# A change to a kernel

A Trainium2 kernel in Tile for eight cores. Each change is traced through the code before it is run; then its result is given, and at the end why.

## The inputs

From the reference program:

~~~python
kernel_name = 'mk_seq_preln_d1_jaxref_r2_58f5d5'
~~~

The reference program's inputs, by name, type and shape, before any split over the cores:

~~~text
L0_attn_hidden_states: bfloat16 [4, 1024, 1024]
L0_attn_Wq: bfloat16 [1024, 1024]
L0_attn_bq: bfloat16 [1024]
L0_attn_Wk: bfloat16 [1024, 1024]
L0_attn_bk: bfloat16 [1024]
L0_attn_Wv: bfloat16 [1024, 1024]
L0_attn_bv: bfloat16 [1024]
L0_ffn_weight: bfloat16 [1024, 1024]
L0_ffn_scale_weight: bfloat16 [1024]
L0_ffn_bias: bfloat16 [1024]
~~~

## The kernel

This version passes the check below.

~~~python
import concourse.bass as bass
from concourse import mybir
from concourse.masks import make_identity
from concourse.libnrt import (
    PhysicalAddress,
    get_dma_mask_from_physical,
    logical_to_physical_core_id,
)
F32 = mybir.dt.float32
BF = mybir.dt.bfloat16
ALU = mybir.AluOpType
ACT = mybir.ActivationFunctionType
AX = mybir.AxisListType
GROUP = [list(range(8))]
HEADS = ("core_b", "hbm")
def input_shard_spec():
    return {
        "L0_attn_hidden_states": ("core_a", HEADS, None),
        "L0_attn_Wq": (None, HEADS),
        "L0_attn_Wk": (None, HEADS),
        "L0_attn_Wv": (None, HEADS),
        "L0_attn_bq": (HEADS,),
        "L0_attn_bk": (HEADS,),
    }
def kernel(tc, ins, outs):
    nc = tc.nc
    x = ins["L0_attn_hidden_states"]
    out = outs[0]
    P = 128
    with (
        tc.sbuf_pool(name="const", bufs=1) as cp,
        tc.sbuf_pool(name="work", bufs=1) as wp,
        tc.sbuf_pool(name="stream", bufs=3) as sp,
        tc.psum_pool(name="psum", bufs=2) as pp,
        tc.tile_pool(name="dram", bufs=1, space=bass.MemoryType.DRAM) as dp,
    ):
        def ps(tag, shape, dt, bufs):
            return pp.tile(shape, dt, name=tag, tag=tag, bufs=bufs)
        ident = cp.tile([P, P], BF, name="ident")
        make_identity(nc, ident[:])
        strip = cp.tile([P, 64], BF, name="strip")
        nc.vector.memset(strip[:], 0.0)
        for s in range(2):
            nc.vector.memset(strip[64 * s : 64 * s + 64, 31 + s : 32 + s], 1.0)
        pfx = cp.tile([32, 32], BF, name="pfx")
        nc.vector.memset(pfx[:], 0.0)
        for c in (8, 16, 24):
            nc.vector.tensor_tensor(pfx[:, c:32], pfx[:, c:32], ident[0:32, 0 : 32 - c], op=ALU.add)
        forced = cp.tile([32, 256], F32, name="forced")
        nc.vector.memset(forced[:], 0.0)
        nc.vector.memset(forced[:, 255:256], 1.0)
        nc.vector.memset(forced[0:24, 255:256], 0.0)
        nc.vector.memset(forced[0:8, 0:1], 1.0)
        iota1 = cp.tile([P, 64], BF, name="iota1")
        nc.gpsimd.iota(iota1[:], pattern=[[1, 64]], base=1, channel_multiplier=0,
                       allow_small_or_imprecise_dtypes=True)
        mhalf = cp.tile([P, 8], F32, name="mhalf")
        nc.vector.memset(mhalf[:], -0.5)
        W = {}
        for k in "qkv":
            W[k] = cp.tile([P, 8, 256], BF, name="w" + k)
        def load_w(k):
            nc.scalar.dma_start(out=W[k][:], in_=ins["L0_attn_W" + k].rearrange("(a p) c -> p a c", p=P))
        xo = [[cp.tile([P, 1024], BF, name=f"xo{p}{t}") for t in range(2)] for p in range(2)]
        for p in range(2):
            for t in range(2):
                nc.sync.dma_start(out=xo[p][t][:], in_=x[p, t * P : (t + 1) * P, :])
        load_w("q")
        brow = cp.tile([P, 2, 2], BF, name="brow")
        with nc.allow_non_contiguous_dma(reason="small bias columns"):
            nc.scalar.dma_start(out=brow[:, 0, :], in_=ins["L0_attn_bq"].rearrange("(m p) -> p m", p=P))
            nc.scalar.dma_start(out=brow[:, 1, :], in_=ins["L0_attn_bk"].rearrange("(m p) -> p m", p=P))
        bcol = cp.tile([P, 2, 2], F32, name="bcol")
        nc.vector.tensor_copy(bcol[:], brow[:])
        load_w("k")
        load_w("v")
        bvb = cp.tile([P, 1024], BF, name="bvb")
        fbb = cp.tile([P, 1024], BF, name="fbb")
        scl_b = cp.tile([P, 8], BF, name="scl_b")
        scl = cp.tile([P, 8], F32, name="scl")
        def layer_norm(src, dst):
            st = sp.tile([P, 2, 6], F32, name="st")
            for c in range(2):
                nc.vector.bn_stats(st[:, c, :], src[:, c * 512 : (c + 1) * 512])
            mv = sp.tile([P, 2], F32, name="mv")
            nc.vector.bn_aggr(mv[:], st[:])
            rs2 = sp.tile([P, 1], F32, name="rs2")
            nc.vector.tensor_scalar(mv[:, 1:2], mv[:, 1:2], 1e-5, None, op0=ALU.add)
            nc.gpsimd.tensor_tensor(rs2[:], mv[:, 1:2], mhalf[:, 0:1], op=ALU.pow)
            nc.vector.tensor_scalar(dst, src, mv[:, 0:1], rs2[:, 0:1], op0=ALU.subtract, op1=ALU.mult)
        def transpose8(src, dst3, eng):
            tp = ps("tp", [P, 8, P], BF, 2)
            for a in range(8):
                nc.tensor.transpose(tp[:, a, :], src[:, a * P : (a + 1) * P], ident[:])
            if eng == 0:
                nc.vector.tensor_copy(dst3, tp[:])
            else:
                nc.scalar.copy(dst3, tp[:])
        pts = [cp.tile([P, 8, 256], BF, name=f"pt{i}") for i in range(2)]
        for t in pts:
            nc.gpsimd.memset(t[64:128, 0, 0:128], 0.0)
            nc.gpsimd.memset(t[0:64, 0, 128:256], 0.0)
        QK = sp.tile([P, 8, 1024], BF, name="QK", tag="big", bufs=3)
        QA = QK[0:65, 0:4, :]
        KA = QK[0:65, 4:8, :]
        nc.gpsimd.memset(KA[64:65, :, :], 1.0)
        VAs = [cp.tile([P, 8, 4, 65], BF, name=f"VA{i}") for i in range(2)]
        for t in VAs:
            nc.gpsimd.memset(t[:, :, :, 64:65], 1.0)
        gblk = [cp.tile([P, P], BF, name=f"gblk{i}") for i in range(2)]
        for t in gblk:
            nc.gpsimd.memset(t[:], 0.0)
        def vkeys(j):
            return slice(j * P - 64, j * P + 64)
        def big(name):
            return sp.tile([P, 8, 1024], BF, name=name, tag="big", bufs=3)
        xnT = [None, None]
        QT = [wp.tile([P, 2, 1024], BF, name=f"QT{i}") for i in range(2)]
        KT = [wp.tile([P, 2, 1024], BF, name=f"KT{i}") for i in range(2)]
        ul = [wp.tile([P, 8, 256], BF, name=f"ul{i}") for i in range(2)]
        q2s = [None, None]
        nmx = [wp.tile([P, 4, 8], BF, name=f"nmx{i}") for i in range(2)]
        def group(arm):
            root = arm.logical - arm.logical % 4
            return arm.logical % 4, [logical_to_physical_core_id(root + d) for d in range(4)]
        def ports(src, dst):
            return get_dma_mask_from_physical(src, dst)
        def spread(sem, dst, pieces, acquire):
            for arm in tc.SwitchCoreId([mybir.EngineType.Pool], n=128):
                r, peers = group(arm)
                me = int(arm) % 128
                for d in range(4):
                    pa = PhysicalAddress.from_phys(peers[d])
                    tcc.remote_dma(dst(r), pieces(d), remote_sem=sem, pid=pa.pnc, routing_id=pa.rid,
                                   dma_engine_mask=ports(me, peers[d]))
                tcc.wait_inc(sem, sum(bin(ports(q, me)).count("1") for q in peers), acquire=[acquire])
        xns = {}
        def ln_own(p, t):
            xn = sp.tile([P, 1024], BF, name="xn", tag="xn", bufs=2)
            layer_norm(xo[p][t][:], xn[:])
            xns[p, t] = xn
        def share_x(p, t):
            stg = sp.tile([P, 8, P], BF, name="stg", tag="stg", bufs=2)
            transpose8(xns[p, t][:], stg[:], 1)
            spread(xsem[2 * p + t], lambda r: xnT[p][:, 2 * r + t, :, :], lambda d: stg[:], xnT[p][:])
        def proj(p, k, bi, dst, halves=(0, 1)):
            for n in halves:
                for m in range(2):
                    acc = ps("mm", [P, 512], F32, 2)
                    for a in range(8):
                        nc.tensor.matmul(acc[:].rearrange("p (b q) -> p b q", q=P), W[k][:, a, m * P : (m + 1) * P],
                                         xnT[p][:, 4 * n : 4 * n + 4, a, :], start=a == 0, stop=a == 7)
                    d = slice(n * 512, (n + 1) * 512)
                    nc.scalar.activation(dst[:, m, d], acc[:], ACT.Identity, bias=bcol[:, bi, m : m + 1])
                    if k == "q":
                        nc.scalar.activation(q2s[p][:, m, d], acc[:], ACT.Square, bias=bcol[:, bi, m : m + 1])
                    yield
        def alloc_q2(p):
            q2s[p] = sp.tile([P, 2, 1024], BF, name="q2", tag="t4", bufs=3)
        def do_q(p, halves=(0, 1)):
            return proj(p, "q", 0, QT[p], halves)
        def qa(p):
            for s in range(2):
                nc.sync.dma_start(out=QA[0:64, s::2, :], in_=QT[p][64 * s : 64 * s + 64, :, :])
        def do_k(p):
            return proj(p, "k", 1, KT[p])
        def ka(p):
            for s in range(2):
                nc.sync.dma_start(out=KA[0:64, s::2, :], in_=KT[p][64 * s : 64 * s + 64, :, :])
        def do_v(p):
            for j in range(8):
                acc = ps("mm", [P, 512], F32, 2)
                for a in range(8):
                    for s in range(2):
                        blk = (7 * s if j == 0 else j - 1 + s)
                        lo = 64 * s if j == 0 else 64 - 64 * s
                        nc.tensor.matmul(acc[64 * s : 64 * s + 64, 0:256], xnT[p][:, blk, a, lo : lo + 64],
                                         W["v"][:, a, :], start=a == 0, stop=a == 7)
                nc.scalar.copy(VAs[p][:, j, :, 0:64], acc[:, 0:256].rearrange("p (h d) -> p h d", d=64))
                yield
        def pass1(p):
            for m in range(2):
                for i in range(4):
                    accs = [ps("sc", [P, 512], F32, 2), ps("gs", [P, 512], F32, 2)]
                    for bb in range(2):
                        b = 2 * i + bb
                        for s in range(2):
                            q = QT[p][64 * s : 64 * s + 64, m, b * P : (b + 1) * P]
                            o = accs[s][:, bb * 256 : (bb + 1) * 256]
                            kk = KT[p][64 * s : 64 * s + 64, m, :]
                            if b == 0:
                                nc.tensor.matmul(o[:, 64:256], q, kk[:, 0:192], start=True, stop=True)
                                nc.tensor.matmul(o[:, 0:64], q, kk[:, 0:64], start=True, stop=True)
                            elif b == 7:
                                nc.tensor.matmul(o[:, 0:192], q, kk[:, 832:1024], start=True, stop=True)
                                nc.tensor.matmul(o[:, 192:256], q, kk[:, 960:1024], start=True, stop=True)
                            else:
                                nc.tensor.matmul(o, q, kk[:, b * P - 64 : b * P + 192], start=True, stop=True)
                    for s in range(2):
                        nc.vector.tensor_reduce(nmx[p][:, 2 * m + s, 2 * i : 2 * i + 2],
                                                accs[s][:].rearrange("p (b k) -> p b k", k=256),
                                                axis=AX.X, op=ALU.max, negate=True)
                    yield
                maxrow(p, m)
        def maxrow(p, m):
            tpm = ps("tp", [P, 8, P], BF, 2)
            nc.tensor.transpose(tpm[0:16, 0, :], nmx[p][:, 2 * m : 2 * m + 2, :].rearrange("p h b -> p (h b)"),
                                ident[:])
            nmT = sp.tile([16, P], BF, name="nmT", bufs=4)
            nc.vector.tensor_copy(nmT[:], tpm[0:16, 0, :])
            nmTs[p, m] = nmT
        nmTs = {}
        def put_max(p):
            for m in range(2):
                nc.sync.dma_start(out=QA[64:65, 2 * m : 2 * m + 2, :].rearrange("o h (b q) -> o (h b) q", q=P),
                                  in_=nmTs[p, m][:])
        def pass2(p):
            VA = VAs[p]
            for h in range(4):
                pt = pts[h % 2]
                for i in range(4):
                    acc = ps("sc", [P, 512], F32, 2)
                    for jj in range(2):
                        j = 2 * i + jj
                        o = acc[:, jj * 256 : (jj + 1) * 256]
                        if j == 0:
                            for s in range(2):
                                nc.tensor.matmul(o[64 * s : 64 * s + 64, s * P : (s + 1) * P],
                                                 KA[:, h, 960 * s : 960 * s + 64], QA[:, h, 896 * s : 896 * s + P],
                                                 start=True, stop=True)
                        else:
                            nc.tensor.matmul(o, KA[:, h, vkeys(j)], QA[:, h, (j - 1) * P : (j + 1) * P],
                                             start=True, stop=True)
                    if i == 0:
                        nc.scalar.activation(pt[0:64, 0, 0:128], acc[0:64, 0:128], ACT.Exp, scale=0.125)
                        nc.scalar.activation(pt[64:128, 0, 128:256], acc[64:128, 128:256], ACT.Exp, scale=0.125)
                        nc.scalar.activation(pt[:, 1, :], acc[:, 256:512], ACT.Exp, scale=0.125)
                    else:
                        nc.scalar.activation(pt[:, 2 * i : 2 * i + 2, :].rearrange("p a k -> p (a k)"), acc[:],
                                             ACT.Exp, scale=0.125)
                    if i % 2:
                        yield
                for i in range(2):
                    pvb = ps("mm", [P, 512], F32, 2)
                    pv = pvb[:, 0:260].rearrange("p (b d) -> p b d", d=65)
                    for bb in range(4):
                        b = 4 * i + bb
                        nc.tensor.matmul(pv[:, bb, :], pt[:, b, (0 if b == 0 else 128) : (128 if b == 0 else 256)],
                                         VA[:, b, h, :], start=True, stop=False)
                        j = (b + 1) % 8
                        hs = 128 if b == 7 else 0
                        nc.tensor.matmul(pv[:, bb, :], pt[:, j, hs : hs + 128], VA[:, j, h, :], start=False, stop=True)
                    rv = sp.tile([P, 4, 1], F32, name="rv")
                    nc.vector.reciprocal(rv[:], pv[:, :, 64:65])
                    nc.vector.tensor_tensor(rv[:], rv[:], nmk[:, p, 4 * i : 4 * i + 4, h], op=ALU.mult)
                    nc.vector.tensor_tensor(ul[p][:, 4 * i : 4 * i + 4, h * 64 : h * 64 + 64], pv[:, :, 0:64],
                                            rv[:].to_broadcast([P, 4, 64]), op=ALU.mult)
                    yield
        def norms():
            n2 = wp.tile([32, 256], F32, name="n2")
            acc = ps("mm", [P, 512], F32, 2)
            k = 0
            for p in range(2):
                for m in range(2):
                    for c in range(4):
                        o = 8 * c + 4 * p + 2 * m
                        nc.tensor.matmul(acc[0:32, 0:256], strip[:, 31 - o : 63 - o],
                                         q2s[p][:, m, c * 256 : (c + 1) * 256], start=k == 0, stop=k == 15)
                        k += 1
            nc.scalar.copy(n2[:], acc[0:32, 0:256])
            return n2
        cdram = dp.tile([32, 64], F32, name="cdram")
        rkT = wp.tile([P, 2, 8, 4, 1], BF, name="rkT")
        nmk = wp.tile([P, 2, 8, 4, 1], F32, name="nmk")
        def topk(n2):
            nw = [wp.tile([32, 256], F32, name=f"nw{i}") for i in range(2)]
            def rounds(src, dst):
                for r in range(8):
                    nc.vector.max(dst[:, r * 8 : r * 8 + 8], src[:])
                    if r < 7:
                        nc.vector.match_replace(nw[r % 2][:], dst[:, r * 8 : r * 8 + 8], src[:], -1.0)
                        src = nw[r % 2]
                    yield
            c64 = wp.tile([32, 64], F32, name="c64")
            yield from rounds(n2, c64)
            nc.sync.dma_start(out=cdram[:], in_=c64[:])
            cand = wp.tile([32, 256], F32, name="cand")
            for c in range(4):
                (nc.sync if c % 2 else nc.scalar).dma_start(
                    out=cand[8 * c : 8 * c + 8, :].rearrange("r (c k) -> r c k", k=64),
                    in_=cdram[:].rearrange("(c r) k -> r c k", r=8))
            for _ in range(9):
                yield
            m8 = wp.tile([32, 64], F32, name="m8")
            yield from rounds(cand, m8)
            mask = nw[0]
            nc.vector.scalar_tensor_tensor(mask[:], n2[:], m8[:, 61:62], forced[:], op0=ALU.is_ge, op1=ALU.max)
            rank = nw[1]
            nc.vector.tensor_tensor_scan(rank[:], mask[:], mask[:], 0.0, op0=ALU.add, op1=ALU.max)
            cnt = wp.tile([32, 1], BF, name="cnt")
            nc.vector.tensor_copy(cnt[:], rank[:, 255:256])
            acc = ps("mm", [P, 512], F32, 2)
            nc.tensor.matmul(acc[0:32, 0:1], pfx[:], cnt[:], start=True, stop=True)
            off = wp.tile([32, 1], F32, name="off")
            nc.vector.tensor_copy(off[:], acc[0:32, 0:1])
            nc.vector.scalar_tensor_tensor(rank[:], rank[:], off[:, 0:1], mask[:], op0=ALU.add, op1=ALU.mult)
            rk = wp.tile([32, 256], BF, name="rk")
            nc.vector.scalar_tensor_tensor(rk[:], rank[:], 64.0, rank[:], op0=ALU.is_le, op1=ALU.mult)
            tpr = ps("tp", [P, 8, P], BF, 2)
            for f in range(2):
                nc.tensor.transpose(tpr[:, f, 0:32], rk[:, f * P : (f + 1) * P], ident[0:32, 0:32])
            for p in range(2):
                nc.vector.tensor_copy(rkT[:, p, :, :, 0].rearrange("q (c f) h -> q f c h", f=2),
                                      tpr[:, 0:2, 0:32].rearrange("q f (c u h) -> q u f c h", u=2, h=4)[:, p])
            nc.vector.tensor_scalar(nmk[:], rkT[:], 0.0, None, op0=ALU.is_equal)
            yield
        Ss = [wp.tile([P, 8, 4, 64], BF, name=f"S{p}") for p in range(2)]
        def onehot(p):
            for b in range(8):
                nc.vector.tensor_tensor(Ss[p][:, b], rkT[:, p, b].to_broadcast([P, 4, 64]),
                                        iota1[:].unsqueeze(1).to_broadcast([P, 4, 64]), op=ALU.is_equal)
        STs = {}
        def qtok(p, m):
            tpq = ps("tp", [P, 8, P], BF, 2)
            for b in range(8):
                nc.tensor.transpose(tpq[:, b, :], QT[p][:, m, b * P : (b + 1) * P], ident[:])
            Qk = sp.tile([P, 8, P], BF, name="Qk", bufs=4)
            nc.scalar.copy(Qk[:], tpq[:])
            Qks[p, m] = Qk
            yield
        Qks = {}
        def global_a(p, m):
            S = Ss[p]
            Qk = Qks[p, m]
            qg = ps("mm", [P, 512], F32, 2)
            for b in range(8):
                nc.tensor.matmul(qg[:, 0:128], Qk[:, b, :],
                                 S[:, b, 2 * m : 2 * m + 2, :].rearrange("p h g -> p (h g)"),
                                 start=b == 0, stop=b == 7)
            QgT = sp.tile([P, 64], BF, name="QgT", bufs=2)
            for s in range(2):
                nc.vector.tensor_copy(QgT[64 * s : 64 * s + 64, :], qg[64 * s : 64 * s + 64, 64 * s : 64 * s + 64])
            yield
            gm = sp.tile([P, 2], F32, name="gm", bufs=2)
            accs = []
            for n in range(2):
                acc = ps("gs", [P, 512], F32, 2)
                accs.append(acc)
                for s in range(2):
                    hp = slice(64 * s, 64 * s + 64)
                    nc.tensor.matmul(acc[hp, :], QgT[hp, :], KT[p][hp, m, n * 512 : (n + 1) * 512],
                                     start=True, stop=True)
                nc.vector.tensor_reduce(gm[:, n : n + 1], acc[:], axis=AX.X, op=ALU.max)
            gn = sp.tile([P, 1], F32, name="gn", bufs=2)
            nc.vector.tensor_scalar(gn[:], gm[:, 0:1], gm[:, 1:2], -0.125, op0=ALU.max, op1=ALU.mult)
            yield
            tps = ps("tp", [P, 8, P], BF, 2)
            for b in range(8):
                nc.tensor.transpose(tps[:, b, :], S[:, b, 2 * m : 2 * m + 2, :].rearrange("p h g -> p (h g)"),
                                    ident[:])
            ST = sp.tile([P, 8, P], BF, name="ST", bufs=4)
            nc.scalar.copy(ST[:], tps[:])
            yield
            Pg = sp.tile([P, 1024], BF, name="Pg", bufs=2)
            gs = sp.tile([P, 2], F32, name="gs", bufs=2)
            for n in range(2):
                nc.scalar.activation(Pg[:, n * 512 : (n + 1) * 512], accs[n][:], ACT.Exp, bias=gn[:, 0:1],
                                     scale=0.125, accum_out=gs[:, n : n + 1])
            gt = sp.tile([P, 1], F32, name="gt", bufs=2)
            nc.vector.tensor_tensor(gt[:], gs[:, 0:1], gs[:, 1:2], op=ALU.add)
            gr = sp.tile([P, 1], F32, name="gr", bufs=2)
            nc.vector.reciprocal(gr[:], gt[:])
            yield
            tpg = ps("tp", [P, 8, P], BF, 2)
            for j in range(8):
                if j == 0:
                    for s in range(2):
                        nc.tensor.transpose(tpg[64 * s : 64 * s + 64, 0, :], Pg[:, 960 * s : 960 * s + 64], ident[:])
                else:
                    nc.tensor.transpose(tpg[:, j, :], Pg[:, vkeys(j)], ident[:])
            PgT = sp.tile([P, 8, P], BF, name="PgT", bufs=2)
            nc.vector.tensor_copy(PgT[:], tpg[:])
            yield
            gc = ps("mm", [P, 512], F32, 2)
            for j in range(8):
                nc.tensor.matmul(gc[:, 0:128].rearrange("p (h d) -> p h d", d=64), PgT[:, j, :],
                                 VAs[p][:, j, 2 * m : 2 * m + 2, 0:64], start=j == 0, stop=j == 7)
            gb2 = gblk2[p][m]
            for s in range(2):
                hp = slice(64 * s, 64 * s + 64)
                nc.vector.tensor_scalar(gb2[hp, hp], gc[hp, hp], gr[hp, :], None, op0=ALU.mult)
            STs[p, m] = (ST, gb2)
            yield
        gblk2 = [gblk, [cp.tile([P, P], BF, name=f"gblkb{i}") for i in range(2)]]
        for t in gblk2[1]:
            nc.gpsimd.memset(t[:], 0.0)
        xbv = xo
        def addb():
            for p in range(2):
                for t in range(2):
                    nc.gpsimd.tensor_tensor(xbv[p][t][:], xo[p][t][:], bvb[:], op=ALU.add)
                    yield
        def combine(p):
            snd = sp.tile([P, 8, 256], BF, name="snd", tag="snd", bufs=1)
            for m in range(2):
                for i in range(2):
                    bs = slice(4 * i, 4 * i + 4)
                    ST, gb2 = STs[p, m]
                    sc = ps("mm", [P, 512], F32, 2)
                    for bb in range(4):
                        nc.tensor.matmul(sc[:, bb * P : (bb + 1) * P], ST[:, 4 * i + bb, :], gb2[:],
                                         start=True, stop=True)
                    nc.vector.tensor_tensor(snd[:, bs, m * P : (m + 1) * P],
                                            sc[:].rearrange("p (b f) -> p b f", f=P),
                                            ul[p][:, bs, m * P : (m + 1) * P], op=ALU.add)
            spread(csem[p], lambda r: rcv[p][:, r, :, :], lambda d: snd[:, 2 * d : 2 * d + 2, :], rcv[p][:])
        def prep_w():
            for o in range(8):
                wn = sp.tile([P, 1024], BF, name="wn", tag="wn", bufs=2)
                nc.scalar.dma_start(out=wn[:], in_=ins["L0_ffn_weight"][o * P : (o + 1) * P, :])
                nc.gpsimd.tensor_scalar(wn[:], wn[:], scl[:, o : o + 1], 0.0, op0=ALU.mult, op1=ALU.add)
                transpose8(wn[:], wT[:, :, o * P : (o + 1) * P], 1)
                yield
        def ffn_in(p):
            out_ = []
            for j in range(2):
                x1t = sp.tile([P, 1024], BF, name="x1t", bufs=2)
                x1 = x1t[:]
                nc.vector.tensor_tensor(x1t[:].rearrange("p (r f) -> p r f", r=4), rcv[p][:, :, j, :],
                                        xbv[p][j][:].rearrange("p (r f) -> p r f", r=4), op=ALU.add)
                xn2 = sp.tile([P, 1024], BF, name="xn2", bufs=2)
                layer_norm(x1, xn2[:])
                out_.append((x1, xn2))
            xb = []
            for j in range(2):
                x1b = sp.tile([P, 1024], F32, name="x1b", tag="t4", bufs=3)
                nc.gpsimd.tensor_tensor(x1b[:], out_[j][0], fbb[:], op=ALU.add)
                xb.append(x1b)
            ffst[p] = (out_, xb)
        ffst = {}
        obs = {}
        def ffn_tile(p, j):
            out_, xb = ffst[p]
            x2T = sp.tile([P, 8, P], BF, name="x2T", bufs=2)
            transpose8(out_[j][1][:], x2T[:], 1)
            yield
            ob = sp.tile([P, 2, 512], BF, name="ob", bufs=2)
            obs[p, j] = ob
            for hf in range(2):
                acc = ps("mm", [P, 512], F32, 2)
                hs = slice(hf * 512, (hf + 1) * 512)
                for a in range(8):
                    nc.tensor.matmul(acc[:], x2T[:, a, :], wT[:, a, hs], start=a == 0, stop=a == 7)
                nc.vector.tensor_tensor(ob[:, hf, :], acc[:], xb[j][:, hs], op=ALU.add)
                yield
        def send(p, j, hf):
            hs = slice(hf * 512, (hf + 1) * 512)
            k = 4 * p + 2 * j + hf
            for arm in tc.SwitchCoreId([mybir.EngineType.Pool, mybir.EngineType.SP], n=128):
                r = arm.logical % 8
                root = arm.logical - r
                dst = logical_to_physical_core_id(root)
                if r:
                    pa = PhysicalAddress.from_phys(dst)
                    tcc.remote_dma(land[k][r], obs[p, j][:, hf, :], remote_sem=osem[k], pid=pa.pnc,
                                   routing_id=pa.rid, dma_engine_mask=ports(int(arm) % 128, dst))
                else:
                    inc = sum(bin(ports(logical_to_physical_core_id(root + o), dst)).count("1") for o in range(1, 8))
                    nc.sync.dma_start(out=out[p][j * P : (j + 1) * P, hs], in_=obs[p, j][:, hf, :])
                    tcc.wait_inc(osem[k], inc, acquire=[land[k][:]])
                    for g in range(2):
                        o = out[2 * g + p].rearrange("(r u q) c -> u r q c", r=4, u=2)[j]
                        lo = 1 - g
                        nc.sync.dma_start(out=o[lo:, :, hs], in_=land[k][4 * g + lo : 4 * g + 4])
        def outputs(p, chunked):
            for j in range(2):
                g = ffn_tile(p, j) if chunked else None
                for hf in range(2):
                    if chunked:
                        next(g)
                        if hf == 0:
                            next(g)
                    send(p, j, hf)
                if chunked:
                    for _ in g:
                        pass
        def run(*gens):
            gens = [iter(g) for g in gens]
            while gens:
                for g in list(gens):
                    if next(g, END) is END:
                        gens.remove(g)
        def chain(*gens):
            for g in gens:
                yield from g
        def call(f, *a):
            f(*a)
            yield
        def idle(n):
            for _ in range(n):
                yield
        END = object()
        def late_loads():
            with nc.allow_non_contiguous_dma(reason="scale columns"):
                nc.scalar.dma_start(out=scl_b[:], in_=ins["L0_ffn_scale_weight"].rearrange("(a p) -> p a", p=P))
            nc.scalar.dma_start(out=bvb[:], in_=ins["L0_attn_bv"][:].partition_broadcast(P))
            nc.scalar.dma_start(out=fbb[:], in_=ins["L0_ffn_bias"][:].partition_broadcast(P))
        rcv = [wp.tile([P, 4, 2, 256], BF, name=f"rcv{p}") for p in range(2)]
        land = [dp.tile([8, P, 512], BF, name=f"land{k}") for k in range(8)]
        for p in range(2):
            xnT[p] = sp.tile([P, 8, 8, P], BF, name=f"xnT{p}", tag="big", bufs=3)
        with (
            tc.manual_schedule(engines={mybir.EngineType.Pool, mybir.EngineType.SP}),
            tc.collective(replica_groups=GROUP, shared_outs=[t[:] for t in (*xnT, *rcv, *land)], sems=14,
                          alternate_barrier_sems=True) as tcc,
        ):
            xsem, csem, osem = tcc.sems[0:4], tcc.sems[4:6], tcc.sems[6:14]
            alloc_q2(0)
            alloc_q2(1)
            ln_own(0, 0)
            ln_own(0, 1)
            share_x(0, 0)
            ln_own(1, 0)
            share_x(0, 1)
            ln_own(1, 1)
            share_x(1, 0)
            share_x(1, 1)
            late_loads()
            run(do_q(0))
            qa(0)
            run(do_q(1))
            n2 = norms()
            nc.vector.tensor_copy(scl[:], scl_b[:])
            run(topk(n2), chain(do_k(0), call(ka, 0), do_v(0), do_k(1)), chain(idle(4), pass1(0), call(put_max, 0)),
                addb(), chain(idle(6), qtok(0, 0), qtok(0, 1), qtok(1, 0), qtok(1, 1)))
            wT = big("wT")
            onehot(0)
            run(global_a(0, 0), chain(pass2(0)), chain(idle(2), global_a(0, 1)), chain(do_v(1), prep_w()))
            combine(0)
            qa(1)
            ka(1)
            run(pass1(1))
            put_max(1)
            onehot(1)
            run(global_a(1, 0), pass2(1), chain(idle(2), global_a(1, 1)),
                chain(idle(2), call(ffn_in, 0), ffn_tile(0, 0), ffn_tile(0, 1)))
            outputs(0, False)
            combine(1)
            ffn_in(1)
            outputs(1, True)
~~~

## The check

Each version is built for the chip and then run in the instruction-level simulator with its race detector on. The run must end, and the outputs must be finite and agree with the reference within bounds. A version can fail by a data race, a semaphore race, a deadlock, NaN or inf, wrong values, a read of memory that it has not written, or a refusal by the build. The simulator fills memory that was never written with NaN and refuses most reads of bytes that still belong to an earlier tile. Tile gives a tile its slot at its first write; tiles of one tag take their slots in the order in which the code first writes them, while other ready work may be reordered; a deadlock over slots is found when the kernel is built. The race detector takes semaphore waits and drains, with what follows from them, as order. Queue order serves between TensorE's matmuls and transposes, except in the row-tile case below; on another engine it does not order a compute instruction's write after an earlier compute instruction's read, whatever the distance. It also counts as data races, when nothing orders them, two engines on one PSUM bank and 32-partition quadrant, reads included; two matmuls from different row tiles of one tiling mode into one bank and quadrant; and two Pool instructions in which different Q7 cores both read or both write the same 16 partitions, the cores being counted from each operand's start partition. A wait on an engine's compute instruction covers its earlier compute instructions. Most reads of SBUF or PSUM bytes last written under another tensor's name are refused, padding included.

## Change 1, to the kernel above

~~~diff
--- before.py
+++ after.py
@@ -43,35 +43,26 @@
         for s in range(2):
             nc.vector.memset(strip[64 * s : 64 * s + 64, 31 + s : 32 + s], 1.0)
         pfx = cp.tile([32, 32], BF, name="pfx")
-        nc.vector.memset(pfx[:], 0.0)
-        for c in (8, 16, 24):
-            nc.vector.tensor_tensor(pfx[:, c:32], pfx[:, c:32], ident[0:32, 0 : 32 - c], op=ALU.add)
         forced = cp.tile([32, 256], F32, name="forced")
-        nc.vector.memset(forced[:], 0.0)
-        nc.vector.memset(forced[:, 255:256], 1.0)
-        nc.vector.memset(forced[0:24, 255:256], 0.0)
-        nc.vector.memset(forced[0:8, 0:1], 1.0)
         iota1 = cp.tile([P, 64], BF, name="iota1")
-        nc.gpsimd.iota(iota1[:], pattern=[[1, 64]], base=1, channel_multiplier=0,
-                       allow_small_or_imprecise_dtypes=True)
         mhalf = cp.tile([P, 8], F32, name="mhalf")
         nc.vector.memset(mhalf[:], -0.5)
         W = {}
         for k in "qkv":
             W[k] = cp.tile([P, 8, 256], BF, name="w" + k)
         def load_w(k):
-            nc.scalar.dma_start(out=W[k][:], in_=ins["L0_attn_W" + k].rearrange("(a p) c -> p a c", p=P))
+            (nc.sync if k == "q" else nc.scalar).dma_start(out=W[k][:], in_=ins["L0_attn_W" + k].rearrange("(a p) c -> p a c", p=P))
         xo = [[cp.tile([P, 1024], BF, name=f"xo{p}{t}") for t in range(2)] for p in range(2)]
         for p in range(2):
             for t in range(2):
                 nc.sync.dma_start(out=xo[p][t][:], in_=x[p, t * P : (t + 1) * P, :])
-        load_w("q")
+            if p == 0:
+                load_w("q")
         brow = cp.tile([P, 2, 2], BF, name="brow")
         with nc.allow_non_contiguous_dma(reason="small bias columns"):
             nc.scalar.dma_start(out=brow[:, 0, :], in_=ins["L0_attn_bq"].rearrange("(m p) -> p m", p=P))
             nc.scalar.dma_start(out=brow[:, 1, :], in_=ins["L0_attn_bk"].rearrange("(m p) -> p m", p=P))
         bcol = cp.tile([P, 2, 2], F32, name="bcol")
-        nc.vector.tensor_copy(bcol[:], brow[:])
         load_w("k")
         load_w("v")
         bvb = cp.tile([P, 1024], BF, name="bvb")
@@ -97,24 +88,16 @@
             else:
                 nc.scalar.copy(dst3, tp[:])
         pts = [cp.tile([P, 8, 256], BF, name=f"pt{i}") for i in range(2)]
-        for t in pts:
-            nc.gpsimd.memset(t[64:128, 0, 0:128], 0.0)
-            nc.gpsimd.memset(t[0:64, 0, 128:256], 0.0)
-        QK = sp.tile([P, 8, 1024], BF, name="QK", tag="big", bufs=3)
+        QK = sp.tile([P, 8, 1024], BF, name="QK", tag="QK", bufs=1)
         QA = QK[0:65, 0:4, :]
         KA = QK[0:65, 4:8, :]
-        nc.gpsimd.memset(KA[64:65, :, :], 1.0)
         VAs = [cp.tile([P, 8, 4, 65], BF, name=f"VA{i}") for i in range(2)]
-        for t in VAs:
-            nc.gpsimd.memset(t[:, :, :, 64:65], 1.0)
         gblk = [cp.tile([P, P], BF, name=f"gblk{i}") for i in range(2)]
-        for t in gblk:
-            nc.gpsimd.memset(t[:], 0.0)
         def vkeys(j):
             return slice(j * P - 64, j * P + 64)
         def big(name):
             return sp.tile([P, 8, 1024], BF, name=name, tag="big", bufs=3)
-        xnT = [None, None]
+        xnT = {}
         QT = [wp.tile([P, 2, 1024], BF, name=f"QT{i}") for i in range(2)]
         KT = [wp.tile([P, 2, 1024], BF, name=f"KT{i}") for i in range(2)]
         ul = [wp.tile([P, 8, 256], BF, name=f"ul{i}") for i in range(2)]
@@ -142,14 +125,16 @@
         def share_x(p, t):
             stg = sp.tile([P, 8, P], BF, name="stg", tag="stg", bufs=2)
             transpose8(xns[p, t][:], stg[:], 1)
-            spread(xsem[2 * p + t], lambda r: xnT[p][:, 2 * r + t, :, :], lambda d: stg[:], xnT[p][:])
+            spread(xsem[2 * p + t], lambda r: xnT[p, t][:, r, :, :], lambda d: stg[:], xnT[p, t][:])
         def proj(p, k, bi, dst, halves=(0, 1)):
             for n in halves:
                 for m in range(2):
                     acc = ps("mm", [P, 512], F32, 2)
-                    for a in range(8):
-                        nc.tensor.matmul(acc[:].rearrange("p (b q) -> p b q", q=P), W[k][:, a, m * P : (m + 1) * P],
-                                         xnT[p][:, 4 * n : 4 * n + 4, a, :], start=a == 0, stop=a == 7)
+                    accv = acc[:].rearrange("p (r t q) -> p t r q", r=2, t=2)
+                    for t in range(2):
+                        for a in range(8):
+                            nc.tensor.matmul(accv[:, t], W[k][:, a, m * P : (m + 1) * P],
+                                             xnT[p, t][:, 2 * n : 2 * n + 2, a, :], start=a == 0, stop=a == 7)
                     d = slice(n * 512, (n + 1) * 512)
                     nc.scalar.activation(dst[:, m, d], acc[:], ACT.Identity, bias=bcol[:, bi, m : m + 1])
                     if k == "q":
@@ -159,14 +144,14 @@
             q2s[p] = sp.tile([P, 2, 1024], BF, name="q2", tag="t4", bufs=3)
         def do_q(p, halves=(0, 1)):
             return proj(p, "q", 0, QT[p], halves)
-        def qa(p):
+        def qa(p, m):
             for s in range(2):
-                nc.sync.dma_start(out=QA[0:64, s::2, :], in_=QT[p][64 * s : 64 * s + 64, :, :])
+                nc.sync.dma_start(out=QA[0:64, 2 * m + s, :], in_=QT[p][64 * s : 64 * s + 64, m, :])
         def do_k(p):
             return proj(p, "k", 1, KT[p])
-        def ka(p):
+        def ka(p, m):
             for s in range(2):
-                nc.sync.dma_start(out=KA[0:64, s::2, :], in_=KT[p][64 * s : 64 * s + 64, :, :])
+                nc.sync.dma_start(out=KA[0:64, 2 * m + s, :], in_=KT[p][64 * s : 64 * s + 64, m, :])
         def do_v(p):
             for j in range(8):
                 acc = ps("mm", [P, 512], F32, 2)
@@ -174,7 +159,7 @@
                     for s in range(2):
                         blk = (7 * s if j == 0 else j - 1 + s)
                         lo = 64 * s if j == 0 else 64 - 64 * s
-                        nc.tensor.matmul(acc[64 * s : 64 * s + 64, 0:256], xnT[p][:, blk, a, lo : lo + 64],
+                        nc.tensor.matmul(acc[64 * s : 64 * s + 64, 0:256], xnT[p, blk % 2][:, blk // 2, a, lo : lo + 64],
                                          W["v"][:, a, :], start=a == 0, stop=a == 7)
                 nc.scalar.copy(VAs[p][:, j, :, 0:64], acc[:, 0:256].rearrange("p (h d) -> p h d", d=64))
                 yield
@@ -210,13 +195,16 @@
             nc.vector.tensor_copy(nmT[:], tpm[0:16, 0, :])
             nmTs[p, m] = nmT
         nmTs = {}
-        def put_max(p):
-            for m in range(2):
-                nc.sync.dma_start(out=QA[64:65, 2 * m : 2 * m + 2, :].rearrange("o h (b q) -> o (h b) q", q=P),
-                                  in_=nmTs[p, m][:])
+        def put_max(p, m):
+            nc.sync.dma_start(out=QA[64:65, 2 * m : 2 * m + 2, :].rearrange("o h (b q) -> o (h b) q", q=P),
+                              in_=nmTs[p, m][:])
         def pass2(p):
             VA = VAs[p]
             for h in range(4):
+                if p == 1 and h % 2 == 0:
+                    ka(1, h // 2)
+                    qa(1, h // 2)
+                    put_max(1, h // 2)
                 pt = pts[h % 2]
                 for i in range(4):
                     acc = ps("sc", [P, 512], F32, 2)
@@ -392,8 +380,6 @@
             STs[p, m] = (ST, gb2)
             yield
         gblk2 = [gblk, [cp.tile([P, P], BF, name=f"gblkb{i}") for i in range(2)]]
-        for t in gblk2[1]:
-            nc.gpsimd.memset(t[:], 0.0)
         xbv = xo
         def addb():
             for p in range(2):
@@ -414,12 +400,17 @@
                                             sc[:].rearrange("p (b f) -> p b f", f=P),
                                             ul[p][:, bs, m * P : (m + 1) * P], op=ALU.add)
             spread(csem[p], lambda r: rcv[p][:, r, :, :], lambda d: snd[:, 2 * d : 2 * d + 2, :], rcv[p][:])
+        wT = []
         def prep_w():
             for o in range(8):
                 wn = sp.tile([P, 1024], BF, name="wn", tag="wn", bufs=2)
                 nc.scalar.dma_start(out=wn[:], in_=ins["L0_ffn_weight"][o * P : (o + 1) * P, :])
                 nc.gpsimd.tensor_scalar(wn[:], wn[:], scl[:, o : o + 1], 0.0, op0=ALU.mult, op1=ALU.add)
-                transpose8(wn[:], wT[:, :, o * P : (o + 1) * P], 1)
+                tp = ps("tp", [P, 8, P], BF, 2)
+                for a in range(8):
+                    nc.tensor.transpose(tp[:, a, :], wn[:, a * P : (a + 1) * P], ident[:])
+                for i in range(2):
+                    nc.scalar.copy(wT[i][:, :, o * P : (o + 1) * P], tp[:, 4 * i : 4 * i + 4, :])
                 yield
         def ffn_in(p):
             out_ = []
@@ -450,7 +441,7 @@
                 acc = ps("mm", [P, 512], F32, 2)
                 hs = slice(hf * 512, (hf + 1) * 512)
                 for a in range(8):
-                    nc.tensor.matmul(acc[:], x2T[:, a, :], wT[:, a, hs], start=a == 0, stop=a == 7)
+                    nc.tensor.matmul(acc[:], x2T[:, a, :], wT[a // 4][:, a % 4, hs], start=a == 0, stop=a == 7)
                 nc.vector.tensor_tensor(ob[:, hf, :], acc[:], xb[j][:, hs], op=ALU.add)
                 yield
         def send(p, j, hf):
@@ -508,39 +499,61 @@
         rcv = [wp.tile([P, 4, 2, 256], BF, name=f"rcv{p}") for p in range(2)]
         land = [dp.tile([8, P, 512], BF, name=f"land{k}") for k in range(8)]
         for p in range(2):
-            xnT[p] = sp.tile([P, 8, 8, P], BF, name=f"xnT{p}", tag="big", bufs=3)
+            for t in range(2):
+                xnT[p, t] = sp.tile([P, 4, 8, P], BF, name=f"xnT{p}{t}", tag="xnT", bufs=4)
+        def setup():
+            nc.vector.memset(pfx[:], 0.0)
+            for c in (8, 16, 24):
+                nc.vector.tensor_tensor(pfx[:, c:32], pfx[:, c:32], ident[0:32, 0 : 32 - c], op=ALU.add)
+            nc.vector.memset(forced[:], 0.0)
+            nc.vector.memset(forced[:, 255:256], 1.0)
+            nc.vector.memset(forced[0:24, 255:256], 0.0)
+            nc.vector.memset(forced[0:8, 0:1], 1.0)
+            nc.gpsimd.iota(iota1[:], pattern=[[1, 64]], base=1, channel_multiplier=0,
+                           allow_small_or_imprecise_dtypes=True)
+            nc.vector.tensor_copy(bcol[:], brow[:])
+            for t in pts:
+                nc.gpsimd.memset(t[64:128, 0, 0:128], 0.0)
+                nc.gpsimd.memset(t[0:64, 0, 128:256], 0.0)
+            nc.gpsimd.memset(KA[64:65, :, :], 1.0)
+            for t in VAs:
+                nc.gpsimd.memset(t[:, :, :, 64:65], 1.0)
+            for t in gblk:
+                nc.gpsimd.memset(t[:], 0.0)
+            for t in gblk2[1]:
+                nc.gpsimd.memset(t[:], 0.0)
         with (
             tc.manual_schedule(engines={mybir.EngineType.Pool, mybir.EngineType.SP}),
-            tc.collective(replica_groups=GROUP, shared_outs=[t[:] for t in (*xnT, *rcv, *land)], sems=14,
+            tc.collective(replica_groups=GROUP, shared_outs=[t[:] for t in (*xnT.values(), *rcv, *land)], sems=14,
                           alternate_barrier_sems=True) as tcc,
         ):
             xsem, csem, osem = tcc.sems[0:4], tcc.sems[4:6], tcc.sems[6:14]
             alloc_q2(0)
             alloc_q2(1)
-            ln_own(0, 0)
-            ln_own(0, 1)
-            share_x(0, 0)
-            ln_own(1, 0)
-            share_x(0, 1)
-            ln_own(1, 1)
-            share_x(1, 0)
-            share_x(1, 1)
+            with tc.manual_schedule(engines={mybir.EngineType.DVE, mybir.EngineType.PE, mybir.EngineType.Activation}):
+                ln_own(0, 0)
+                ln_own(0, 1)
+                share_x(0, 0)
+                ln_own(1, 0)
+                share_x(0, 1)
+                ln_own(1, 1)
+                share_x(1, 0)
+                share_x(1, 1)
+            setup()
             late_loads()
             run(do_q(0))
-            qa(0)
+            for m in range(2):
+                qa(0, m)
             run(do_q(1))
             n2 = norms()
             nc.vector.tensor_copy(scl[:], scl_b[:])
-            run(topk(n2), chain(do_k(0), call(ka, 0), do_v(0), do_k(1)), chain(idle(4), pass1(0), call(put_max, 0)),
+            run(topk(n2), chain(do_k(0), call(ka, 0, 0), call(ka, 0, 1), do_k(1), do_v(0)),
+                chain(idle(4), pass1(0), call(put_max, 0, 0), call(put_max, 0, 1), pass1(1)),
                 addb(), chain(idle(6), qtok(0, 0), qtok(0, 1), qtok(1, 0), qtok(1, 1)))
-            wT = big("wT")
+            wT.extend(sp.tile([P, 4, 1024], BF, name=f"wT{i}", tag="xnT", bufs=4) for i in range(2))
             onehot(0)
             run(global_a(0, 0), chain(pass2(0)), chain(idle(2), global_a(0, 1)), chain(do_v(1), prep_w()))
             combine(0)
-            qa(1)
-            ka(1)
-            run(pass1(1))
-            put_max(1)
             onehot(1)
             run(global_a(1, 0), pass2(1), chain(idle(2), global_a(1, 1)),
                 chain(idle(2), call(ffn_in, 0), ffn_tile(0, 0), ffn_tile(0, 1)))
~~~

### Trace

**1. The diff in order.**
- Writes to `pfx`, `forced`, `iota1`, `bcol`, `pts`, `KA` row 64, `VAs` column 64, `gblk` and `gblk2[1]` move into `setup()`.
- `load_w("q")` moves to the sync queue, between the `xo` loads.
- `QK` gets tag "QK" (1 buffer).
- `xnT` becomes four tiles `[P,4,8,P]`, tag "xnT", 4 buffers. `share_x`, `proj` and `do_v` are reindexed.
- `qa`, `ka` and `put_max` are split by `m`. The calls for sequence 1 move into `pass2(1)`.
- `wT` becomes two tiles `[P,4,1024]` in tag "xnT".
- The LN and share phase sits in an inner `manual_schedule` for DVE, PE and Activation.
- `do_k(1)` precedes `do_v(0)`, and `pass1(1)` joins the first `run`.

**2. Space.** Tag "big" held 3 × 16 KiB. Now QK takes 16 KiB and "xnT" takes 4 × (4·8·128·2 = 8192 B) = 32 KiB, the same 48 KiB. A `wT` half is 4·1024·2 = 8192 B, so it fits a slot exactly.

**3. Does every moved write precede its first read?** `setup()` runs after the last `share_x` and before `run(do_q(0))`.
- `bcol` is first read in `proj`, and `strip` stays early.
- `mhalf` is needed by `layer_norm` and keeps its memset at the top. `ident` also stays.
- `pfx`, `forced` and `iota1` serve `topk` and `onehot`, both later.
- `pts`, `KA` and `VAs` serve `pass2`, and `gblk` serves `global_a`.

`gblk2` is bound before `setup()` is called. No read loses its writer.

**4. Shard indexing.** Sender r writes `xnT[p, t][:, r, :, :]`, shape [P,8,128], from `stg` of the same shape. The old block was 2r+t. `do_v` uses `xnT[p, blk % 2][:, blk // 2, ...]`. For j=0, blocks 0 and 7 give tiles (0, r=0) and (1, r=3). For j=4, blocks 3 and 4 give (1,1) and (0,2). For j=7, blocks 6 and 7 give (0,3) and (1,3). All match.

**5. `proj` accumulation.** `accv` is "p (r t q) -> p t r q", so `accv[:, t]` covers columns 256r+128t+q. For n=0, t=1, the moving operand is ranks 0 and 1 of `xnT[p,1]`, which are blocks 1 and 3 at columns 128 and 384. For n=1, ranks 2 and 3 give blocks 4 to 7. This is the right order.

Does t=1's `start` in the same 2 KiB bank spoil t=0? The Trainium skill's PSUM page says `first_mm` clears bits over the bank and leaves the data. The t=0 group has ended with a==7 before t=1 begins, so nothing accumulates there again. Its sums stand when ACT reads `acc`.

**6. Remote waits.** Each spread now acquires its own `xnT[p, t][:]` on `xsem[2*p+t]`. The same four peers increment it by the same masks as before, so the count in `wait_inc` holds. Both t tiles are read in `proj`, so both acquires precede it. `shared_outs` lists all four, and they are first written in the same order, (0,0), (0,1), (1,0), (1,1).

**7. Can `wT` get its slots?** The four `xnT` tiles fill all four. `wT[0]` is first written by `prep_w`, chained after `do_v(1)`. Readers of `xnT[0,*]` are `do_q(0)`, `do_k(0)` and `do_v(0)`, all emitted in earlier runs, so two slots are freed without needing `wT`. No peer writes them late, since the xsem waits have already covered every remote piece. The two `nc.scalar.copy` calls fill `[P,4,128]` each from tp rows 0–3 and 4–7. `wT[a // 4][:, a % 4, hs]` reads row a back, after all eight o have been written.

**8. First `run`, by trip.** `do_k(0)` yields on trips 1–4, `ka(0,0)` on 5, `ka(0,1)` on 6, `do_k(1)` on 7–10 and `do_v(0)` on 11–18. `pass1(0)` runs on trips 5–12, with its first tile after `KT[0]` is written. Trip 13 finishes `maxrow(0,1)` and does `put_max(0,0)`, and trip 14 does `put_max(0,1)`. `pass1(1)` starts on trip 15, after `KT[1]` is complete on trip 10, and `QT[1]` came earlier. Its `maxrow` calls fall on trips 19 and 23. `nmT` has `bufs=4` for exactly four tiles, so `nmTs[1, m]` survives until `pass2(1)`.

**9. PSUM slots there.** The tags tp, mm, sc and gs take 2 banks each, 8 in all. Each tile in this run is drained by a reduce or copy that needs no later tile of its tag. `topk` asks for mm and tp on trip 26, after `do_v(0)`. No cycle appears.

**10. QK reuse.** `qa` and `ka` write head 2m+s, as `s::2` did. In `pass2(1)` at h=0 heads 0 and 1 are loaded with maxima for `2m:2m+2`, and at h=2 heads 2 and 3. Could these overwrite what `pass2(0)` still reads? Its matmuls are all emitted in the previous `run` on the same tile, so Tile gives the DMAs a wait on them. KA row 64 keeps its ones, since `ka` touches rows 0:64 only. On the ordered SP queue these DMAs depend on `QT`, `KT`, `nmT` and earlier matmuls, nothing queued behind them.

**11. The inner manual block.** Could code order jam? `xn` has two buffers. `ln_own(1,0)` needs the slot of (0,0), whose transposes are in the preceding `share_x(0,0)`. `ln_own(1,1)` likewise follows `share_x(0,1)`. `stg` (2 buffers) for (1,0) follows the remote send of (0,0), which is earlier on Pool. The Pool `pow` of `ln_own(1,0)` queues behind the first `wait_inc`, but every core sends before that wait, so it clears. How nested blocks combine their engine sets is not visible in the printed lines; data dependencies hold either way.

**12. New Pool neighbours.** In `setup()`, `t[64:128]` starts at partition 64 and `VAs` at 0, so different Q7 cores serve partition 64. They write different tensors and no byte twice, which alone does not clear them, since the rule goes by partitions; but the same memsets stood in the same written order in the kernel before the change, which passes. `pts`' two memsets are disjoint in both partitions and columns. `load_w` is a plain copy, legal on sync.

**13. Weighing.** No index, slot, wait or first write fails. The riskiest access is `wT` over the `xnT` slots, which remote cores write. It is closed by the `wait_inc(..., acquire=[xnT[p, t][:]])` lines and by `do_v(0)` being emitted earlier. The residual risk is the nested `manual_schedule`. The forecast is a pass.

Verdict before the run: it passes the check (chance of passing: 82 in 100).

### Result

The version passed the check.

## Why change 1 passed

A near version read memory that it had not written, or went out of bounds:

~~~text
concourse.bass_interp.WorkerFailure: Worker process crashed during simulation: 1 (exit code 1), 2 (exit code 1), 3 (exit code 1), 4 (exit code 1), 5 (exit code 1), 6 (exit code 1), 7 (exit code 1), 8 (exit code 1)
Worker 1 raised RuntimeError: Attempt to read data for sbuf tensor KT1_154 (id: 35) accessed memory that's partially uninitialized
(The other workers' errors are in this exception's `raised`, and on stderr.)
~~~

From that version to this one:

~~~diff
--- before.py
+++ after.py
@@ -548,5 +548,5 @@
             n2 = norms()
             nc.vector.tensor_copy(scl[:], scl_b[:])
-            run(topk(n2), chain(do_k(0), call(ka, 0, 0), call(ka, 0, 1), do_v(0), do_k(1)),
+            run(topk(n2), chain(do_k(0), call(ka, 0, 0), call(ka, 0, 1), do_k(1), do_v(0)),
                 chain(idle(4), pass1(0), call(put_max, 0, 0), call(put_max, 0, 1), pass1(1)),
                 addb(), chain(idle(6), qtok(0, 0), qtok(0, 1), qtok(1, 0), qtok(1, 1)))
~~~

The easiest place to break was `pass1(1)`, which now shares a `run` with the generator that fills `KT[1]`. Tile takes dependencies from the order in which code is traced, so a read traced before its write gets no wait for it. That order is what `run` produces, and the code decides the case.

In this version `do_k(1), do_v(0)` puts `do_k(1)` on trips 7 to 10. `pass1(1)` starts on trip 15, after `idle(4)`, eight `pass1(0)` trips and two `put_max` trips, so `KT[1]` is complete first.

The near version had `do_v(0), do_k(1)`: `do_v(0)` took trips 7 to 14 and `do_k(1)` trips 15 to 18. `proj` loops `n` outside `m`, so trip 15 wrote columns 0:512 of `m=0`, and `pass1(1)` read 0:320 of them. On trip 16 `do_k(1)` wrote only `m=1`, while `pass1(1)` at `i=1`, `b=3` read `kk[:, b * P - 64 : b * P + 192]`, columns 320:576. Columns 512:576 of `m=0` were written on trip 17. The message names `KT1` as "partially uninitialized" but no instruction; this matmul is likely the one. The two versions differ only in that chain.

On a chip. No chip run of this version is shown, and a pass in the simulator leaves that open.

The trace in hindsight. Step 8 decided it: its trips (7–10 for `do_k(1)`, 15 for `pass1(1)`, 19 and 23 for the `maxrow` calls) recount correctly, and so does trip 26 in step 9.

Step 11 is false in "queues behind the first `wait_inc`, but every core sends before that wait, so it clears": by default `wait_inc` only declares a coming count, executes nothing and holds no engine. Later accesses of the `acquire` buffer wait for the count; the marker itself does not hold `pow`.

The result shows, for the simulator, that neither the nested `manual_schedule` blocks of step 11 nor the slot reuse in step 7 breaks the kernel; how the nested blocks combine still rests on lines not printed.

To carry over. When generators are interleaved round-robin, count the trip of each write and each read of a shared tile, with the column ranges and loop nesting, whenever a chain is reordered or a reader joins the run.
